# A change to a kernel

A Trainium2 kernel in raw Bass. Each change is traced through the code before it is run; then its result is given, and at the end why.

## The inputs

From the reference program:

~~~python
kernel_name = 'mk_xattn_ffn_d4_seqx_r8_9a5f14'
~~~

The reference program's inputs, by name, type and shape:

~~~text
x: float32 [32, 64, 256]
ctx_2048: float32 [32, 64, 256]
L0_xattn_gamma: float32 []
L0_ffn_gate_w: float32 [704, 256]
L0_ffn_up_w: float32 [704, 256]
L0_ffn_down_w: float32 [256, 704]
L0_ffn_gate_s: float32 [704]
L0_ffn_up_s: float32 [704]
L0_ffn_down_s: float32 [256]
L1_xattn_Wq: float32 [256, 256]
L1_xattn_bq: float32 [256]
L1_xattn_Wkv: float32 [256, 512]
L1_xattn_bkv: float32 [512]
L1_xattn_Wp: float32 [256, 256]
L1_xattn_bp: float32 [256]
L1_ffn_wq: float32 [256, 2048]
L1_ffn_bq: float32 [2048]
L1_ffn_wk: float32 [256, 2048]
L1_ffn_bk: float32 [2048]
L1_ffn_wv: float32 [256, 2048]
L1_ffn_bv: float32 [2048]
L1_ffn_wo: float32 [2048, 256]
L1_ffn_bo: float32 [256]
L1_ffn_ln1_w: float32 [256]
L1_ffn_ln1_b: float32 [256]
L1_ffn_ln2_w: float32 [256]
L1_ffn_ln2_b: float32 [256]
L1_ffn_w_gate: float32 [256, 4]
L1_ffn_we1: float32 [4, 256, 256]
L1_ffn_be1: float32 [4, 256]
L1_ffn_we2: float32 [4, 256, 256]
L1_ffn_be2: float32 [4, 256]
L2_xattn_w_in: float32 [192, 64]
L2_xattn_b_in: float32 [192]
L2_xattn_w_out: float32 [64, 64]
L2_xattn_b_out: float32 [64]
L2_xattn_w_ct: float32 [64, 64]
L2_xattn_b_ct: float32 [64]
L2_ffn_w1: float32 [1024, 256]
L2_ffn_g1: float32 [256]
L2_ffn_w2: float32 [1024, 256]
L2_ffn_g2: float32 [256]
L2_ffn_w3: float32 [256, 1024]
L2_ffn_g3: float32 [1024]
L3_ffn_gate_w: float32 [8, 256]
L3_ffn_w_gate: float32 [8, 256, 176]
L3_ffn_w_up: float32 [8, 256, 176]
L3_ffn_w_down: float32 [8, 176, 256]
L3_ffn_sw_gate: float32 [256, 352]
L3_ffn_sw_up: float32 [256, 352]
L3_ffn_sw_down: float32 [352, 256]
~~~

## The kernel

This version passes the check below. Parts that the changes do not touch are left out, as marked.

~~~python
from contextlib import ExitStack
import concourse.bass as bass
from concourse import mybir
F32 = mybir.dt.float32
BF16 = mybir.dt.bfloat16
I16 = mybir.dt.int16
ALU = mybir.AluOpType
ACT = mybir.ActivationFunctionType
AX = mybir.AxisListType
P = 128
NB, S, D = 32, 64, 256
N_TOK = NB * S
NT = N_TOK // P
DC = D // P
BANK = 512
NBLK = N_TOK // BANK
TPB = BANK // P
EPS_LN = 1e-5
ROUND = 12582912.0
LN255 = 5.541263545158426
class Program:
    ENGINES = ("tensor", "vector", "scalar", "gpsimd", "sync")
    def __init__(self, nc, ctx):
# ... lines 24 to 27 left out
        self.done = {e: ctx.enter_context(nc.semaphore(f"done_{e}")) for e in self.ENGINES[:4]}
        self.count = {}
        self.dma_sems = {}
    def _wait(self, engine, waits):
        stack = list(waits)
        while stack:
# ... lines 34 to 40 left out
            if self.waited[engine].get(name, 0) < value:
                self.waited[engine][name] = value
                self.queue[engine].append(lambda e, s=sem, v=value: e.wait_ge(s, v))
    def run(self, engine, emit, *waits, signal=True):
        self._wait(engine, waits)
# ... lines 46 to 49 left out
        sem = self.done[engine]
        self.count[name] = self.count.get(name, 0) + 1
        self.queue[engine].append(lambda e: emit(e).then_inc(sem, 1))
        return (name, sem, self.count[name])
    def pe(self, emit, *waits, signal=False):
        return self.run("tensor", emit, *waits, signal=signal)
    def dve(self, emit, *waits):
        return self.run("vector", emit, *waits)
    def act(self, emit, *waits):
        return self.run("scalar", emit, *waits)
    def pool(self, emit, *waits):
        return self.run("gpsimd", emit, self.here("gpsimd"), *waits)
    def dma(self, name, out, in_, *waits, queue="sync"):
        if name not in self.dma_sems:
            self.dma_sems[name] = self.ctx.enter_context(self.nc.semaphore(f"dma_{name}"))
        sem = self.dma_sems[name]
        self._wait(queue, waits)
        self.count[name] = self.count.get(name, 0) + 16
        self.queue[queue].append(lambda e: e.dma_start(out, in_).then_inc(sem, 16))
        return (name, sem, self.count[name])
    def here(self, engine):
        name = f"done_{engine}"
        return (name, self.done[engine], self.count[name]) if self.count.get(name) else None
    def everything(self):
        tokens = [(f"done_{e}", s, self.count[f"done_{e}"]) for e, s in self.done.items()
                  if self.count.get(f"done_{e}")]
        return tokens + [(n, s, self.count[n]) for n, s in self.dma_sems.items()]
    def barrier(self):
        for engine in self.ENGINES:
            self._wait(engine, self.everything())
# ... lines 80 to 90 left out
class Ring:
    def __init__(self, views):
        self.slots = [[v, []] for v in views]
        self.n = 0
    def take(self):
        slot = self.slots[self.n % len(self.slots)]
        self.n += 1
        free, slot[1] = slot[1], []
        return slot, free
def build(nc, A, out, upto=8, start=0):
    outer = ExitStack()
    with outer:
        p = Program(nc, outer)
        def sbuf(ctx, name, shape, dt=F32):
            return ctx.enter_context(nc.sbuf_tensor(name, shape, dt))[:]
        psum = outer.enter_context(nc.psum_tensor("psum", [P, 8 * BANK], F32))[:]
        def bank(i, n=1):
            return psum[:, i * BANK:(i + n) * BANK]
        x = sbuf(outer, "x_res", [P, NT, D])
        ctx_nat = sbuf(outer, "ctx_nat", [P, NT, D])
        ident = sbuf(outer, "ident", [P, P])
        ident_b = sbuf(outer, "ident_b", [P, P], BF16)
        ones = sbuf(outer, "ones", [P, P])
        stats = sbuf(outer, "ln_stats", [P, NT, 6])
# ... lines 115 to 140 stand in the diff
            evac_turn[0] += 1
            if evac_turn[0] % 2:
                return p.act(lambda e: e.copy(dst, src), *waits)
            return p.dve(lambda e: e.tensor_copy(dst, src), *waits)
        def transpose_all(src, src_ready, dst, ring, n_chunks=DC, idt=None, cast=None, affine=None):
            idt = ident if idt is None else idt
            done = []
            for b in range(NBLK):
                toks = []
                for c in range(n_chunks):
                    slot, free = ring.take()
                    view = slot[0][:, 0:BANK] if cast is None else slot[0].bitcast(BF16)[:, 0:BANK]
                    for i in range(TPB):
                        t = b * TPB + i
                        last = p.pe(lambda e, t=t, c=c, i=i, view=view: e.transpose(
                            view[:, i * P:(i + 1) * P], src[:, t, c * P:(c + 1) * P], idt),
                            free, src_ready[t], ident_ready, signal=(i == TPB - 1))
                    read = view if cast is None else slot[0].bitcast(cast)[:, 0:BANK]
                    to = dst[:, c, b * BANK:(b + 1) * BANK]
                    if affine is None:
                        ev = evacuate(to, read, last)
                    else:
                        w_col, b_col, col_in = affine
                        ev = p.act(lambda e, to=to, read=read, c=c: e.activation(
                            to, read, ACT.Identity, scale=w_col[:, c:c + 1], bias=b_col[:, c:c + 1]),
                            last, col_in)
                    slot[1] = [ev]
                    toks.append(ev)
                done.append(toks)
            return done
        def split3(src, parts, tmp, *waits):
            a = p.dve(lambda e: e.tensor_copy(parts[0], src), p.here("vector"), *waits)
            a = p.dve(lambda e: e.tensor_tensor(tmp, src, parts[0], ALU.subtract), a)
# ... lines 174 to 218 stand in the diff
                        st = p.dma(f"parts_out{i}{side}", parts_dram[side, t].rearrange("a p d -> p a d"),
                                   parts[i][side], ready[side])
# ... lines 221 to 233 stand in the diff
                        m = p.pe(lambda e, o=o, h=h: e.matmul(
                            o, q_stack[0:MAX_ROW, j, h * P:(h + 1) * P], k_stack[0:MAX_ROW, j, :],
                            start=True, stop=band is None), free, state[t]["loads"],
                            signal=(band is None and h == 1))
                        if band is not None:
                            m = p.pe(lambda e, o=o, h=h: e.matmul(
                                o, ident_b, band[:, h, :], start=False, stop=True),
                                signal=(h == 1))
                    mx = p.dve(lambda e: e.tensor_reduce(
                        nmax[i][:, 2 * j:2 * j + 2], slot[0].rearrange("p (h l) -> p h l", h=2),
                        AX.X, ALU.max, negate=True), m, nmax_free[i])
                    slot[1] = [mx]
                    state[t]["mx"] = mx
# ... lines 247 to 254 stand in the diff
                        m = p.pe(lambda e, a=a: e.transpose(v[:, a * P:(a + 1) * P], np_[:, a, :], ident_b),
                                 free, s, signal=(a == 2))
                    ev = p.dve(lambda e: e.tensor_copy(nt_.rearrange("r a q -> r (a q)"), v), m, nmax_free[i])
                    slot[1] = [ev]
# ... lines 259 to 336 stand in the diff
            for i in range(4):
                last = p.dve(lambda e, i=i: e.tensor_copy(
                    vtm[:, :, :, i, i * HD8:(i + 1) * HD8], v[:, :, :, i, :]), *waits)
            return last
        def layer_0():
# ... lines 342 to 386 stand in the diff
            row = sbuf(ctx_, name, [P, n])
            return row, p.dma(name, row, vec.partition_broadcast(P))
        def loaded(ctx_, name, shape, view):
            buf = sbuf(ctx_, name, shape)
            return buf, p.dma(name, buf, view)
        def wide_ffn(tag, n_rows, ups, down_w, w_in, yT, yT_ready, hidden, finish, routing=None):
            n_tiles = -(-n_rows // P)
            rows = [min(P, n_rows - P * i) for i in range(n_tiles)]
            with ExitStack() as c:
                hT = [sbuf(c, f"{tag}_hT{i}", [P, n_tiles, BANK]) for i in range(2)]
                up_ring = Ring([bank(i) for i in range(6)])
                out_ring = Ring([bank(6), bank(7)])
                h_free = [[], []]
                state = {}
                def up(b):
                    toks = []
                    for i in range(n_tiles):
                        got = []
                        for w in ups:
                            slot, free = up_ring.take()
                            for ch in range(DC):
                                last = p.pe(lambda e, ch=ch, s=slot, w=w, i=i: e.matmul(
                                    s[0][0:rows[i], :], w[:, ch, i * P:i * P + rows[i]],
# ... lines 410 to 412 left out
                            got.append((slot, last))
                        if routing is not None:
                            selector, combT, comb_ready = routing
                            slot, free = up_ring.take()
                            last = p.pe(lambda e, s=slot, i=i: e.matmul(
                                s[0][0:rows[i], :], selector[:, i * P:i * P + rows[i]],
                                combT[:, b * BANK:(b + 1) * BANK], start=True, stop=True),
                                free, comb_ready, signal=True)
                            got.append((slot, last))
                        toks.append(hidden(b, i, rows[i], got, hT[b % 2], h_free[b % 2]))
                    state[b] = toks
                def down(b):
                    for i in range(TPB):
                        t = b * TPB + i
                        slot, free = out_ring.take()
                        for k in range(n_tiles):
                            last = p.pe(lambda e, k=k, i=i, s=slot: e.matmul(
                                s[0][:, 0:D], hT[b % 2][0:rows[k], k, i * P:(i + 1) * P],
                                down_w[0:rows[k], k, :], start=(k == 0), stop=(k == n_tiles - 1)),
                                free, state[b][k], w_in, signal=(k == n_tiles - 1))
                        x_ready[t] = finish(t, slot, last)
# ... lines 434 to 439 left out
            p.barrier()
        def norm_transposed(c, tag, src, src_ready, affine=None):
            yT = sbuf(c, f"{tag}_yT", [P, DC, N_TOK])
            with ExitStack() as c2:
                y = sbuf(c2, f"{tag}_y", [P, NT, D])
                y_ready = layernorm(src, src_ready, y)
                ready = transpose_all(y, y_ready, yT, Ring([bank(i) for i in range(8)]), affine=affine)
                p.barrier()
            return yT, ready
        def route(c, tag, logits, E, softmax_again, *waits):
            pr = sbuf(c, f"{tag}_pr", [P, NT, E])
# ... lines 451 to 455 left out
            a = p.dve(lambda e: e.tensor_reduce(one, logits, AX.X, ALU.max), *waits)
# ... lines 457 to 485 left out
        def routing_stack(c, tag, comb, comb_ready, E, n_rows, selector_dram, always=0):
# ... lines 487 to 489 left out
            with ExitStack() as c2:
                sel32, s_in = loaded(c2, f"{tag}_sel32", [K, n_rows], selector_dram)
                split = sbuf(c2, f"{tag}_split", [P, NT, 3, PART_ROWS], BF16)
                tmp = sbuf(c2, f"{tag}_ctmp", [P, NT, E])
# ... lines 494 to 498 left out
                ring = Ring([bank(0), bank(1)])
                for b in range(NT // 8):
# ... lines 501 to 507 left out
                    done = p.dve(lambda e, b=b, vb=vb: e.tensor_copy(
                        combT[:, b * 8 * P:(b + 1) * 8 * P], vb[0:K, :]), m)
                    slot[1] = [done]
                p.barrier()
            return selector, combT, [done, s_done]
        INTER = A["l1_gate_wT"].shape[1]
        def layer_1():
            with ExitStack() as c:
# ... lines 516 to 525 left out
                def l1_hidden(b, i, r, got, hT, h_free):
                    gate, up_ = got
                    sl, free = silu_buf.take()
                    a = p.act(lambda e: e.activation(sl[0][0:r], gate[0][0][0:r, :], ACT.Silu,
                                                     scale=sc[0:r, 0, i:i + 1]), gate[1], free, s_in)
# ... lines 531 to 549 left out
        NH, HD = 16, 16
        HALF = N_TOK // 2
        def layer_2():
            with ExitStack() as c:
# ... lines 554 to 562 left out
                with ExitStack() as c2:
                    y = sbuf(c2, "l2_y", [P, NT, D])
                    y_ready = layernorm(x, x_ready, y)
# ... lines 566 to 573 left out
                    bv_in = p.dma("l2_bv", bv_col, A["w_l2_bv"])
                    ring = Ring([bank(i) for i in range(8)])
# ... lines 576 to 581 left out
                    for ch in range(DC):
                        evs = []
                        for b in range(NBLK):
# ... lines 585 to 590 left out
                            ev = p.act(lambda e, ch=ch, b=b, s=slot: e.activation(
                                vT[:, ch, b * BANK:(b + 1) * BANK], s[0], ACT.Identity,
                                bias=bv_col[:, ch:ch + 1]), m, bv_in)
# ... lines 594 to 684 left out
                p.barrier()
# ... lines 686 to 796 left out
                p.barrier()
# ... lines 798 to 827 left out
            p.barrier()
# ... lines 829 to 836 left out
        def layer_3_attention(h3, h3_ready):
            H3, HD3, HALF3 = 16, 128, 64
            with ExitStack() as c:
# ... lines 840 to 851 left out
                bv_row, bv_in = broadcast_row(c, "l3_bv", A["L1_ffn_bv"], H3 * HD3)
# ... lines 853 to 883 left out
                def project(b, h):
                    got = {}
                    for s_, bias in (("q", bq), ("k", bk)):
# ... lines 887 to 893 left out
                        bc, bfree = by_cos.take()
                        out_, ofree = rot[s_].take()
                        for lo in (0, HALF3):
                            hi = HALF3 - lo
                            a1 = p.act(lambda e, lo=lo, hi=hi, s=slot, sw=sw, bias=bias: e.activation(
                                sw[0][hi:hi + HALF3], s[0][lo:lo + HALF3], ACT.Identity,
                                bias=bias[lo:lo + HALF3, h:h + 1]), m, sfree, cols_in)
# ... lines 901 to 941 left out
                def attend3(n):
# ... lines 943 to 950 left out
                    pt, pfree = pT.take()
                    ev = p.act(lambda e: e.copy(pt[0], slot[0]), m, pfree)
                    slot[1] = [ev]
                    v_, v_toks = st3[n]["v"]
                    slot2, free2 = att_ring.take()
                    for i in range(TPB):
                        m = p.pe(lambda e, i=i: e.matmul(
                            slot2[0][:, i * P:(i + 1) * P], v_[0][:, i, (h % 4) * HD3:(h % 4 + 1) * HD3],
                            pt[0][:, i * P:(i + 1) * P], start=True, stop=True),
                            free2, ev, v_toks, signal=(i == TPB - 1))
# ... lines 961 to 963 left out
                    ev = p.act(lambda e: e.copy(o_[0], slot2[0]), m, ofree)
# ... lines 965 to 1003 left out
            p.barrier()
        def layer_3_mixture(h3, h3_ready):
            with ExitStack() as c:
# ... lines 1007 to 1011 left out
                cols, cols_in = loaded(c, "l3_cols_b", list(A["w_l3_cols"].shape), A["w_l3_cols"])
                be1 = cols[:, 40:48]
                be2_row, be2_in = broadcast_row(c, "l3_be2", A["w_l3_be2"], E3 * D)
                yT, yT_ready = norm_transposed(c, "l3b", h3, h3_ready, affine=(cols[:, 4:6], cols[:, 6:8], cols_in))
                logits = bank(0)[:, 0:NT * E3].rearrange("p (t e) -> p t e", e=E3)
# ... lines 1017 to 1024 left out
                def l3_hidden(b, i, r, got, hT, h_free):
                    up_, weight = got
                    sl, free = act_buf.take()
                    a = p.act(lambda e: e.activation(sl[0], up_[0][0], ACT.Gelu, bias=be1[:, i:i + 1]),
                              up_[1], free, cols_in)
# ... lines 1030 to 1035 left out
                def l3_finish(t, slot, last):
                    a = p.pool(lambda e: e.tensor_tensor(x[:, t, :], x[:, t, :], h3[:, t, :], ALU.add),
                               h3_ready[t])
                    a = p.dve(lambda e: e.tensor_tensor(x[:, t, :], x[:, t, :], slot[0][:, 0:D], ALU.add), a, last)
                    slot[1] = [a]
                    for e_ in range(E3):
                        a = p.dve(lambda e, e_=e_: e.scalar_tensor_tensor(
                            x[:, t, :], be2_row[:, e_ * D:(e_ + 1) * D], comb[:, t, e_:e_ + 1], x[:, t, :],
                            ALU.mult, ALU.add), a, be2_in)
                    return a
                wide_ffn("l3", E3 * I3, [we1], we2, [w1_in, w2_in], yT, yT_ready, l3_hidden, l3_finish, routing)
        if start <= 3 < upto:
            layer_3()
        def layer_4():
            with ExitStack() as c:
                y = sbuf(c, "l4_y", [P, NT, D])
                bd, bd_in = loaded(c, "l4_bd", [P, 5, P], A["w_l4_bd"])
                cols, cols_in = loaded(c, "l4_cols", [P, 4], A["w_l4_cols"])
                bv_row, bv_in = broadcast_row(c, "l4_bv", A["w_l4_bv"], P)
# ... lines 1055 to 1078 stand in the diff
                            s[0][:, h * P:(h + 1) * P], y[:, t, h * P:(h + 1) * P], bd[:, 2, :],
                            start=True, stop=True), sfree, signal=(h == 1))
                    v = slot[0][:, 0:D].rearrange("p (c g i d) -> p c g i d", c=2, g=4, i=4)
                    r = bv_row.rearrange("p (g i d) -> p g i d", g=4, i=4)
# ... lines 1083 to 1111 stand in the diff
            H5 = A["w_l5_w1T"].shape[1]
            HC = H5 // P
            with ExitStack() as c:
                wq5 = [sbuf(c, f"l5_wq{i}", [P, DC, H5] if i < 2 else [P, HC, D], BF16) for i in range(3)]
                consts5 = sbuf(c, "l5_consts", [P, 3, 6])
                g_row = [broadcast_row(c, f"l5_g{i + 1}", A[f"L2_ffn_g{i + 1}"], D if i < 2 else H5)
                         for i in range(3)]
                ring = Ring([bank(i) for i in range(8)])
                with ExitStack() as c2:
                    for i in range(3):
# ... lines 1122 to 1125 left out
                        a = p.dve(lambda e, k=k, f=flat: e.tensor_reduce(
                            k[:, 0:1], f, AX.X, ALU.add, apply_absolute_value=True), w_in)
                        slot, free = ring.take()
# ... lines 1129 to 1133 left out
                        a1 = p.dve(lambda e, k=k: e.tensor_scalar(k[:, 2:3], k[:, 1:2], 1e-8, None, ALU.add), a)
                        a1 = p.dve(lambda e, k=k: e.reciprocal(k[:, 2:3], k[:, 2:3]), a1)
                        a2 = p.dve(lambda e, k=k: e.tensor_scalar(k[:, 3:4], k[:, 1:2], -1.0, 1.0,
                                                                  ALU.mult, ALU.add), a)
                        a2 = p.dve(lambda e, k=k: e.reciprocal(k[:, 3:4], k[:, 3:4]), a2)
                        a2 = p.dve(lambda e, k=k: e.tensor_scalar(k[:, 4:5], k[:, 1:2], 1.0, None, ALU.add), a2)
                        a2 = p.dve(lambda e, k=k: e.tensor_tensor(k[:, 4:5], k[:, 4:5], k[:, 3:4], ALU.mult), a2)
                        t_ = p.act(lambda e, f=flat, k=k: e.activation(f, f, ACT.Tanh, scale=k[:, 2:3]), a1)
                        l_ = p.act(lambda e, k=k: e.activation(k[:, 5:6], k[:, 4:5], ACT.Ln), a2)
                        p.dve(lambda e, k=k: e.tensor_scalar(k[:, 5:6], k[:, 5:6], 0.5, None, ALU.mult), l_)
                        a = p.dve(lambda e, f=flat: e.tensor_scalar(f, f, ROUND, -ROUND, ALU.add, ALU.add), t_)
                        w_ready = p.dve(lambda e, i=i, f=flat: e.tensor_copy(
                            wq5[i].rearrange("p c h -> p (c h)"), f), a)
                    p.barrier()
# ... lines 1148 to 1153 left out
                with ExitStack() as c2:
# ... lines 1155 to 1157 left out
                    y_ready = layernorm(x, x_ready, y)
                    for t in range(NT):
                        a = p.act(lambda e, t=t: e.activation(z[0][:, t, :], y[:, t, :], ACT.Square,
                                                              accum_out=ss[:, t:t + 1]), y_ready[t])
# ... lines 1162 to 1184 left out
                    p.barrier()
# ... lines 1186 to 1210 left out
                p.barrier()
# ... lines 1212 to 1218 left out
                for t in range(NT):
# ... lines 1220 to 1241 left out
                    ev = p.act(lambda e, s=slot, hq=hq: e.copy(
# ... lines 1243 to 1245 left out
                    for k in range(HC):
                        m = p.pe(lambda e, k=k, s=slot, hq=hq: e.matmul(
                            s[0][:, 0:D], hq[0][:, k, :], wq5[2][:, k, :], start=(k == 0), stop=(k == HC - 1)),
                            free, ev, signal=(k == HC - 1))
# ... lines 1250 to 1254 left out
            p.barrier()
        if start <= 5 < upto:
            layer_5()
        def layer_6():
            with ExitStack() as c:
                y = sbuf(c, "l6_y", [P, NT, D])
                y_ready = layernorm(x, x_ready, y)
                vT6 = Ring([sbuf(c, f"l6_vT{i}", [P, DC, P]) for i in range(2)])
                score6 = Ring([sbuf(c, f"l6_score{i}", [P, DC, D]) for i in range(3)])
                ring = Ring([bank(i) for i in range(6)])
                o_ring = Ring([bank(6), bank(7)])
                for t in range(NT):
                    slot, free = ring.take()
                    for ch in range(DC):
                        m = p.pe(lambda e, t=t, ch=ch, s=slot: e.transpose(
                            s[0][:, ch * P:(ch + 1) * P], ctx_nat[:, t, ch * P:(ch + 1) * P], ident),
                            free, ctx_in, ident_in, signal=(ch == 1))
# ... lines 1272 to 1299 left out
            p.barrier()
# ... lines 1301 to 1343 left out
        def store_all():
            for t in range(NT):
                out_sem.append(p.dma("out", out.rearrange("b s d -> (b s) d")[t * P:(t + 1) * P, :],
# ... lines 1347 to 1364 left out
    ch = np.arange(D)
    band = np.where(np.abs(ch[:, None] - ch[None, :]) <= 64, 0.0, -3e38).astype(np.float32)
    band = np.ascontiguousarray(band.reshape(2, P, D).transpose(1, 0, 2))
# ... lines 1368 to 1389 left out
    cols = [columns(a.pop("L1_ffn_" + n)) for n in ("ln1_w", "ln1_b", "ln2_w", "ln2_b", "bq", "bk")]
# ... lines 1391 to 1404 left out
    cols = [b_in[0:S], b_in[S:2 * S], a.pop("L2_xattn_b_out"), a.pop("L2_xattn_b_ct")]
# ... lines 1406 to 1429 left out
~~~

## The check

Each version is built for the chip and then run in the instruction-level simulator with its race detector on. The run must end, and the outputs must be finite and agree with the reference within bounds. A version can fail by a data race, a semaphore race, a deadlock, NaN or inf, wrong values, a read of memory that it has not written, or a refusal by the build. The simulator fills memory that was never written with NaN and refuses most reads of bytes that still belong to an earlier tile. The race detector takes semaphore waits and drains, with what follows from them, as order. Queue order serves between TensorE's matmuls and transposes, except in the row-tile case below; on another engine it does not order a compute instruction's write after an earlier compute instruction's read, whatever the distance. It also counts as data races, when nothing orders them, two engines on one PSUM bank and 32-partition quadrant, reads included; two matmuls from different row tiles of one tiling mode into one bank and quadrant; and two Pool instructions in which different Q7 cores both read or both write the same 16 partitions, the cores being counted from each operand's start partition. A wait on an engine's compute instruction covers its earlier compute instructions. Most reads of SBUF or PSUM bytes last written under another tensor's name are refused, padding included.

## Change 1, to the kernel above

~~~diff
--- before.py
+++ after.py
@@ -115,26 +115,42 @@
         moments = sbuf(outer, "ln_moments", [P, NT, 2])
         std = sbuf(outer, "ln_std", [P, NT])
         rstd = sbuf(outer, "ln_rstd", [P, NT])
-        x_in = p.dma("x_in", x, A["x"].rearrange("b s d -> (b s) d").rearrange("(t p) d -> p t d", p=P))
-        ctx_in = p.dma("ctx_in", ctx_nat,
-                       A["ctx_2048"].rearrange("b s d -> (b s) d").rearrange("(t p) d -> p t d", p=P))
+        LOAD = 4
+        x_ready, ctx_ready = [], []
+        for name, dst, ready in (("x", x, x_ready), ("ctx_2048", ctx_nat, ctx_ready)):
+            rows = A[name].rearrange("b s d -> (b s) d").rearrange("(t p) d -> p t d", p=P)
+            for g in range(0, NT, LOAD):
+                ready += [p.dma(f"{name}_in{g}", dst[:, g:g + LOAD], rows[:, g:g + LOAD])] * LOAD
+        ctx_in = list(ctx_ready)
         ident_in = p.dma("ident_in", ident, A["c_ident"])
         ident_ready = p.dve(lambda e: e.tensor_copy(ident_b, ident), ident_in)
         ones_ready = p.pool(lambda e: e.memset(ones, 1.0))
-        x_ready = [x_in] * NT
-        def layernorm(src, src_ready, dst):
-            for t in range(NT):
-                s = p.dve(lambda e, t=t: e.bn_stats(stats[:, t, :], src[:, t, :]), src_ready[t])
-            for t in range(NT):
-                m = p.dve(lambda e, t=t: e.bn_aggr(moments[:, t, :], stats[:, t, :]), s)
-            v = p.dve(lambda e: e.tensor_scalar(std, moments[:, :, 1], EPS_LN, None, ALU.add), m)
-            v = p.act(lambda e: e.activation(std, std, ACT.Sqrt), v)
-            v = p.dve(lambda e: e.reciprocal(rstd, std), v)
+        def layernorm(src, src_ready, dst, gain=1.0):
+            GROUP = 4
             done = []
-            for t in range(NT):
-                done.append(p.dve(lambda e, t=t: e.tensor_scalar(
-                    dst[:, t, :], src[:, t, :], moments[:, t, 0:1], rstd[:, t:t + 1],
-                    ALU.subtract, ALU.mult), v))
+            pending = None
+            for g in range(0, NT + GROUP, GROUP):
+                if g < NT:
+                    for t in range(g, g + GROUP):
+                        s = p.dve(lambda e, t=t: e.bn_stats(stats[:, t, :], src[:, t, :]), src_ready[t])
+                    for t in range(g, g + GROUP):
+                        m = p.dve(lambda e, t=t: e.bn_aggr(moments[:, t, :], stats[:, t, :]), s)
+                    v = p.dve(lambda e, g=g: e.tensor_scalar(
+                        std[:, g:g + GROUP], moments[:, g:g + GROUP, 1], EPS_LN, None, ALU.add), m)
+                    v = p.act(lambda e, g=g: e.activation(
+                        std[:, g:g + GROUP], std[:, g:g + GROUP], ACT.Sqrt), v)
+                    new = (g, v)
+                if pending is not None:
+                    h, v = pending
+                    v = p.dve(lambda e, h=h: e.reciprocal(rstd[:, h:h + GROUP], std[:, h:h + GROUP]), v)
+                    if gain != 1.0:
+                        v = p.dve(lambda e, h=h: e.tensor_scalar(
+                            rstd[:, h:h + GROUP], rstd[:, h:h + GROUP], gain, None, ALU.mult), v)
+                    for t in range(h, h + GROUP):
+                        done.append(p.dve(lambda e, t=t: e.tensor_scalar(
+                            dst[:, t, :], src[:, t, :], moments[:, t, 0:1], rstd[:, t:t + 1],
+                            ALU.subtract, ALU.mult), v))
+                pending = new
             return done
         evac_turn = [0]
         def evacuate(dst, src, *waits):
@@ -174,45 +190,55 @@
             a = p.dve(lambda e: e.tensor_copy(parts[1], tmp), a)
             a = p.dve(lambda e: e.tensor_tensor(tmp, tmp, parts[1], ALU.subtract), a)
             return p.dve(lambda e: e.tensor_copy(parts[2], tmp), a)
+        def split3_pool(src, parts, tmp, *waits):
+            p.pool(lambda e: e.tensor_copy(parts[0], src), *waits)
+            p.pool(lambda e: e.tensor_tensor(tmp, src, parts[0], ALU.subtract))
+            p.pool(lambda e: e.tensor_copy(parts[1], tmp))
+            return p.pool(lambda e: e.tensor_tensor(parts[2], tmp, parts[1], ALU.subtract))
         HD8 = 8
         NH8 = P // HD8
         Q_PART = [0, 0, 1, 0, 1, 2]
         K_PART = [0, 1, 0, 2, 1, 0]
         MAX_ROW = 96
-        def small_head_attention(tag, make_qk, vt_ready, vt_masked, band, finish):
+        ZERO_ROW = 32
+        N_STACK = 4
+        CLOSE_DELAY = 3
+        def small_head_attention(tag, prepare, make_qk, vt_ready, vt_masked, band, finish):
             with ExitStack() as c:
                 stacks = [[sbuf(c, f"{tag}_q_stack{i}", [P, NH8, D], BF16),
-                           sbuf(c, f"{tag}_k_stack{i}", [P, NH8, D], BF16)] for i in range(3)]
+                           sbuf(c, f"{tag}_k_stack{i}", [P, NH8, D], BF16)] for i in range(N_STACK)]
                 parts = [[sbuf(c, f"{tag}_parts{i}{s}", [P, 3, D], BF16) for s in "qk"] for i in range(2)]
                 tmp = sbuf(c, f"{tag}_split_tmp", [P, D])
+                max_tmp = sbuf(c, f"{tag}_max_tmp", [P, 2 * NH8])
                 nmax = [sbuf(c, f"{tag}_nmax{i}", [P, 2 * NH8]) for i in range(2)]
                 nmax_p = [sbuf(c, f"{tag}_nmaxp{i}", [P, 3, 2 * NH8], BF16) for i in range(2)]
                 nmax_t = [sbuf(c, f"{tag}_nmaxt{i}", [2 * NH8, 3, P], BF16) for i in range(2)]
-                probs = Ring([sbuf(c, f"{tag}_probs{i}", [P, 2, 2 * D]) for i in range(4)])
+                probs = Ring([sbuf(c, f"{tag}_probs{i}", [P, 2, 2 * D]) for i in range(6)])
                 ones_m = sbuf(c, f"{tag}_ones_m", [P, 4, 4 * HD8])
-                recip = sbuf(c, f"{tag}_recip", [P, D])
+                recip = Ring([sbuf(c, f"{tag}_recip{i}", [P, D]) for i in range(2)])
                 parts_dram = nc.dram_tensor(f"{tag}_parts_dram", [2, NT, 3, P, D], BF16).ap()
                 max_dram = nc.dram_tensor(f"{tag}_max_dram", [NT, 3, NH8 * D], BF16).ap()
                 zeroed = []
                 for q_stack, k_stack in stacks:
-                    p.pool(lambda e, q=q_stack: e.memset(q, 0.0))
-                    z = p.pool(lambda e, k=k_stack: e.memset(k, 0.0))
-                    zeroed.append(p.pool(lambda e, k=k_stack: e.memset(k[MAX_ROW:P], 1.0), z))
+                    zq = p.pool(lambda e, q=q_stack: e.memset(q[ZERO_ROW:P], 0.0))
+                    zk = p.dve(lambda e, k=k_stack: e.memset(k[ZERO_ROW:P], 0.0))
+                    zeroed.append([zq, p.dve(lambda e, k=k_stack: e.memset(k[MAX_ROW:P], 1.0), zk)])
                 z = p.pool(lambda e: e.memset(ones_m, 0.0))
                 for i in range(4):
                     ones_m_ready = p.pool(lambda e, i=i: e.memset(
                         ones_m[:, i, i * HD8:(i + 1) * HD8], 1.0), z)
-                score_ring = Ring([bank(0), bank(1)])
-                st_ring = Ring([bank(2, 2), bank(4, 2)])
+                prepare()
+                score_ring = Ring([bank(0), bank(1), bank(2)])
+                st_ring = Ring([bank(3), bank(4), bank(5)])
                 out_ring = Ring([bank(6), bank(7)])
                 order = [g * 4 + i for i in range(4) for g in range(4)]
-                stack_free = [[], [], []]
+                stack_free = [[] for _ in range(N_STACK)]
                 parts_free = [[], []]
                 nmax_free = [[], []]
                 state = {}
                 def load(t):
                     i = t % 2
-                    ready = make_qk(t, parts[i], tmp, parts_free[i], score_ring)
+                    ready = yield from make_qk(t, parts[i], tmp, parts_free[i], score_ring)
                     loads = []
                     parts_free[i] = []
                     for side in range(2):
@@ -221,13 +247,15 @@
                         parts_free[i].append(st)
                         for r, part in enumerate((Q_PART, K_PART)[side]):
                             src = parts_dram[side, t, part].rearrange("(j i) d -> i j d", i=HD8)
-                            ld = p.dma(f"stack_in{t % 3}{side}", stacks[t % 3][side][HD8 * r:HD8 * (r + 1)],
-                                       src, st, zeroed[t % 3], stack_free[t % 3])
+                            ld = p.dma(f"stack_in{t % N_STACK}{side}",
+                                       stacks[t % N_STACK][side][HD8 * r:HD8 * (r + 1)],
+                                       src, st, zeroed[t % N_STACK], stack_free[t % N_STACK])
                         loads.append(ld)
-                    state[t] = {"loads": loads}
+                    state[t]["loads"] = loads
+                    yield
                 def scores(t, j):
                     i = t % 2
-                    q_stack, k_stack = stacks[t % 3]
+                    q_stack, k_stack = stacks[t % N_STACK]
                     slot, free = score_ring.take()
                     for h in range(2):
                         o = slot[0][:, h * D:(h + 1) * D]
@@ -247,8 +275,9 @@
                 def maxima(t):
                     i = t % 2
                     np_, nt_ = nmax_p[i], nmax_t[i]
-                    s = split3(nmax[i], [np_[:, a, :] for a in range(3)], tmp[:, 0:2 * NH8],
+                    s = split3(nmax[i], [np_[:, a, :] for a in range(3)], max_tmp,
                                state[t]["mx"], nmax_free[i])
+                    yield
                     slot, free = score_ring.take()
                     v = slot[0].bitcast(BF16)[0:2 * NH8, 0:3 * P]
                     for a in range(3):
@@ -259,78 +288,94 @@
                     o = p.dma(f"max_out{i}", max_dram[t].rearrange("a (r q) -> r a q", q=P), nt_, ev)
                     nmax_free[i] = [o]
                     state[t]["max_in"] = p.dma(
-                        f"max_in{t % 3}", stacks[t % 3][0][MAX_ROW:MAX_ROW + 3].rearrange("a j d -> a (j d)"),
-                        max_dram[t], o, stack_free[t % 3])
+                        f"max_in{t % N_STACK}",
+                        stacks[t % N_STACK][0][MAX_ROW:MAX_ROW + 3].rearrange("a j d -> a (j d)"),
+                        max_dram[t], o, stack_free[t % N_STACK])
+                    yield
                 def pair(t, n):
                     i = t % 2
-                    q_stack, k_stack = stacks[t % 3]
-                    slot, free = st_ring.take()
+                    q_stack, k_stack = stacks[t % N_STACK]
+                    pr, pfree = probs.take()
                     for a in range(2):
+                        slot, free = st_ring.take()
                         j = order[2 * n + a]
                         for h in range(2):
-                            o = slot[0][:, (2 * a + h) * D:(2 * a + h + 1) * D]
+                            o = slot[0][:, h * D:(h + 1) * D]
                             m = p.pe(lambda e, o=o, h=h, j=j: e.matmul(
                                 o, k_stack[0:MAX_ROW + 3, j, h * P:(h + 1) * P],
                                 q_stack[0:MAX_ROW + 3, j, :], start=True, stop=band is None),
-                                free, state[t]["max_in"], signal=(band is None and a == 1 and h == 1))
+                                free, state[t]["max_in"], signal=(band is None and h == 1))
                             if band is not None:
                                 m = p.pe(lambda e, o=o, h=h: e.matmul(
                                     o, ident_b, band[:, h, :], start=False, stop=True),
-                                    signal=(a == 1 and h == 1))
-                    pr, pfree = probs.take()
-                    ex = p.act(lambda e: e.activation(pr[0].rearrange("p a n -> p (a n)"), slot[0], ACT.Exp),
-                               m, pfree)
-                    slot[1] = [ex]
+                                    signal=(h == 1))
+                        ex = p.act(lambda e, a=a, s=slot: e.activation(pr[0][:, a, :], s[0], ACT.Exp), m, pfree)
+                        slot[1] = [ex]
                     state[t].setdefault("pairs", []).append((pr, ex))
                     state[t]["st_done"] = m
-                def values(t, quad):
-                    if quad == 0:
+                def values(t, quad, h):
+                    if quad == 0 and h == 0:
                         state[t]["out"] = out_ring.take()
                     slot, free = state[t]["out"]
                     (pr0, ex0), (pr1, ex1) = state[t]["pairs"][2 * quad:2 * quad + 2]
                     vt = vt_masked(t)
-                    for h in range(2):
-                        for what in range(2):
-                            for g in range(4):
-                                pr = (pr0, pr1)[g // 2][0]
-                                lhs = vt[:, h, g, quad, :] if what == 0 else ones_m[:, quad, :]
-                                first = quad == 0 and h == 0 and what == 0
-                                m = p.pe(lambda e, g=g, pr=pr, lhs=lhs, what=what, h=h, first=first: e.matmul(
-                                    slot[0][32 * g:32 * g + 32, what * D:(what + 1) * D], lhs,
-                                    pr[:, g % 2, h * D:(h + 1) * D], start=first,
-                                    stop=(quad == 3 and h == 1), skip_group_check=True,
-                                    tile_position=(0, 32 * g)),
-                                    free, ex0, ex1, vt_ready(t), ones_m_ready,
-                                    signal=(h == 1 and what == 1 and g == 3))
-                    pr0[1] = [m]
-                    pr1[1] = [m]
-                    state[t]["pv"] = m
-                recip_free = []
+                    for what in range(2):
+                        for g in range(4):
+                            pr = (pr0, pr1)[g // 2][0]
+                            lhs = vt[:, h, g, quad, :] if what == 0 else ones_m[:, quad, :]
+                            first = quad == 0 and h == 0 and what == 0
+                            m = p.pe(lambda e, g=g, pr=pr, lhs=lhs, what=what, first=first: e.matmul(
+                                slot[0][32 * g:32 * g + 32, what * D:(what + 1) * D], lhs,
+                                pr[:, g % 2, h * D:(h + 1) * D], start=first,
+                                stop=(quad == 3 and h == 1), skip_group_check=True,
+                                tile_position=(0, 32 * g)),
+                                free, ex0, ex1, state[t]["vt"], ones_m_ready,
+                                signal=(h == 1 and what == 1 and g == 3))
+                    if h == 1:
+                        pr0[1] = [m]
+                        pr1[1] = [m]
+                        state[t]["pv"] = m
                 def close(t):
+                    for _ in range(CLOSE_DELAY):
+                        yield
                     slot = state[t]["out"][0]
-                    r = p.dve(lambda e: e.reciprocal(recip, slot[0][:, D:2 * D]), state[t]["pv"], p.here("vector"),
-                              list(recip_free))
-                    a = p.dve(lambda e: e.tensor_tensor(recip, slot[0][:, 0:D], recip, ALU.mult), r)
+                    recip_, rfree = recip.take()
+                    r = p.dve(lambda e: e.reciprocal(recip_[0], slot[0][:, D:2 * D]), state[t]["pv"], rfree)
+                    yield
+                    a = p.dve(lambda e: e.tensor_tensor(recip_[0], slot[0][:, 0:D], recip_[0], ALU.mult), r)
                     slot[1] = [a]
-                    recip_free[:] = [finish(t, recip, a, score_ring)]
-                load(0)
-                for t in range(NT + 1):
-                    if t + 1 < NT:
-                        load(t + 1)
-                    for n in range(NH8 // 2):
+                    yield
+                    yield from finish(t, recip_, a, score_ring)
+                per_tile = NH8 // 2
+                lead = per_tile + per_tile // 2
+                lag = per_tile + per_tile // 2
+                background = []
+                for g in range(-lead, NT * per_tile + lag + 2 * per_tile):
+                    t, n = divmod(g + lead, per_tile)
+                    if n == 0 and t < NT:
+                        state[t] = {}
+                        background.append(load(t))
+                    t, n = divmod(g, per_tile)
+                    if 0 <= t < NT:
+                        scores(t, 2 * n)
+                        scores(t, 2 * n + 1)
+                        if n == per_tile - 1:
+                            background.append(maxima(t))
+                    if g - lag >= 0:
+                        t, n = divmod(g - lag - 3, per_tile)
+                        if 0 <= t < NT:
+                            values(t, n // 2, n % 2)
+                            if n == per_tile - 1:
+                                background.append(close(t))
+                        t, n = divmod(g - lag, per_tile)
                         if t < NT:
-                            scores(t, 2 * n)
-                            scores(t, 2 * n + 1)
-                        if t >= 1:
-                            pair(t - 1, n)
-                            if n % 2 == 1 and n >= 3:
-                                values(t - 1, n // 2 - 1)
-                    if t >= 1:
-                        values(t - 1, 3)
-                        stack_free[(t - 1) % 3] = [state[t - 1]["st_done"]]
-                        close(t - 1)
-                    if t < NT:
-                        maxima(t)
+                            pair(t, n)
+                            if n == 0:
+                                state[t]["vt"] = vt_ready(t)
+                            if n == per_tile - 1:
+                                stack_free[t % N_STACK] = [state[t]["st_done"]]
+                    background = [task for task in background if next(task, "ended") != "ended"]
+                assert not background
             p.barrier()
         def masked_values(vtm, src_bank, *waits):
             v = src_bank.rearrange("p (c g i d) -> p c g i d", c=2, g=4, i=4)
@@ -342,45 +387,33 @@
             with ExitStack() as c:
                 gamma = sbuf(c, "gamma", [P, 1])
                 gamma_in = p.dma("gamma_in", gamma, A["L0_xattn_gamma"].partition_broadcast(P))
-                vtm = [sbuf(c, f"l0_vtm{i}", [P, 2, 4, 4, 32]) for i in range(2)]
+                N_VT = 4
+                vtm = [sbuf(c, f"l0_vtm{i}", [P, 2, 4, 4, 32]) for i in range(N_VT)]
                 vtm_zero = [p.pool(lambda e, v=v: e.memset(v, 0.0)) for v in vtm]
                 y = sbuf(c, "l0_y", [P, NT, D])
-                y_ready = layernorm(x, x_ready, y)
-                vt_state = {}
+                y_ready, vt_ready, vt_free = [], {}, {}
                 def l0_qk(t, parts, tmp, free, ring):
-                    q = p.dve(lambda e: e.tensor_scalar(y[:, t, :], y[:, t, :], HD8 ** -0.5, None, ALU.mult),
-                              y_ready[t])
-                    q = split3(y[:, t, :], [parts[0][:, a, :] for a in range(3)], tmp, q, free)
-                    k = split3(ctx_nat[:, t, :], [parts[1][:, a, :] for a in range(3)], tmp, q, ctx_in, free)
+                    q = split3_pool(y[:, t, :], [parts[0][:, a, :] for a in range(3)], tmp, y_ready[t], free)
+                    k = split3_pool(ctx_nat[:, t, :], [parts[1][:, a, :] for a in range(3)], tmp, ctx_ready[t])
+                    slot, free = ring.take()
+                    for ch in range(DC):
+                        m = p.pe(lambda e, ch=ch: e.transpose(
+                            slot[0][:, ch * P:(ch + 1) * P], ctx_nat[:, t, ch * P:(ch + 1) * P], ident),
+                            free, ctx_ready[t], ident_in, signal=(ch == 1))
+                    slot[1] = [masked_values(vtm[t % N_VT], slot[0][:, 0:D], m, vtm_zero[t % N_VT],
+                                             vt_free.get(t - N_VT))]
+                    vt_ready[t] = slot[1][0]
+                    yield
                     return [q, k]
-                vt_ctx = sbuf(c, "l0_vt_all", [P, NT, D])
-                tr_ring = Ring([bank(i) for i in range(8)])
-                for t in range(NT):
-                    slot, free = tr_ring.take()
-                    for ch in range(DC):
-                        m = p.pe(lambda e, t=t, ch=ch, s=slot: e.transpose(
-                            s[0][:, ch * P:(ch + 1) * P], ctx_nat[:, t, ch * P:(ch + 1) * P], ident),
-                            free, ctx_in, ident_in, signal=(ch == 1))
-                    ev = evacuate(vt_ctx[:, t, :], slot[0][:, 0:D], m)
-                    slot[1] = [ev]
-                    vt_state[t] = ev
-                vt_made = {}
-                def l0_vt(t):
-                    return vtm[t % 2]
-                def l0_vt_ready(t):
-                    if t not in vt_made:
-                        vt_made[t] = masked_values(vtm[t % 2], vt_ctx[:, t, :], vt_state[t], vtm_zero[t % 2],
-                                                   l0_free[t % 2])
-                    return vt_made[t]
-                l0_free = [[], []]
-                p.barrier()
                 def l0_finish(t, att, ready, ring):
-                    l0_free[t % 2] = [ready]
+                    vt_free[t] = ready
                     done = p.dve(lambda e: e.scalar_tensor_tensor(
-                        x[:, t, :], att, gamma[:, 0:1], x[:, t, :], ALU.mult, ALU.add), ready, gamma_in)
+                        x[:, t, :], att[0], gamma[:, 0:1], x[:, t, :], ALU.mult, ALU.add), ready, gamma_in)
+                    att[1] = [done]
                     x_ready[t] = done
-                    return done
-                small_head_attention("l0", l0_qk, l0_vt_ready, l0_vt, None, l0_finish)
+                    yield
+                small_head_attention("l0", lambda: y_ready.extend(layernorm(x, x_ready, y, gain=HD8 ** -0.5)),
+                                     l0_qk, lambda t: vt_ready[t], lambda t: vtm[t % N_VT], None, l0_finish)
         if start <= 0 < upto:
             layer_0()
         def broadcast_row(ctx_, name, vec, n):
@@ -1055,24 +1088,31 @@
                 band32, band_in = loaded(c, "l4_band32", [P, 2, D], A["c_band"])
                 band = sbuf(c, "l4_band", [P, 2, D], BF16)
                 band_ready = p.act(lambda e: e.copy(band, band32), band_in)
-                vtm = [sbuf(c, f"l4_vtm{i}", [P, 2, 4, 4, 32]) for i in range(3)]
+                N_VT = 4
+                vtm = [sbuf(c, f"l4_vtm{i}", [P, 2, 4, 4, 32]) for i in range(N_VT)]
                 vtm_zero = [p.pool(lambda e, v=v: e.memset(v, 0.0)) for v in vtm]
-                qk = sbuf(c, "l4_qk", [P, D])
-                gated = sbuf(c, "l4_gated", [P, D])
-                y_ready = layernorm(x, x_ready, y)
-                vt_tok, vt_free = {}, {}
+                qk = Ring([sbuf(c, f"l4_qk{i}", [P, D]) for i in range(2)])
+                gated = Ring([sbuf(c, f"l4_gated{i}", [P, D]) for i in range(2)])
+                q_bias = sbuf(c, "l4_q_bias", [P, 1])
+                q_bias_ready = p.dve(lambda e: e.tensor_scalar(
+                    q_bias, cols[:, 0:1], HD8 ** -0.5, None, ALU.mult), cols_in)
+                y_ready, vt_tok, vt_free = [], {}, {}
                 def l4_qk(t, parts, tmp, free, ring):
                     ready = []
-                    for s_ in range(2):
+                    for s_, (scale, bias) in enumerate(((HD8 ** -0.5, q_bias), (1.0, cols[:, 1:2]))):
                         slot, sfree = ring.take()
                         m = p.pe(lambda e, s=slot, s_=s_: e.matmul(
                             s[0][:, 0:D], bd[:, s_, :], y[:, t, :], start=True, stop=True),
                             sfree, y_ready[t], bd_in, band_ready, signal=True)
-                        a = p.dve(lambda e, s=slot, s_=s_: e.tensor_scalar(
-                            qk, s[0][:, 0:D], cols[:, s_:s_ + 1], HD8 ** -0.5 if s_ == 0 else 1.0,
-                            ALU.add, ALU.mult), m, cols_in, p.here("vector"))
+                        buf, bfree = qk.take()
+                        a = p.act(lambda e, s=slot, b=buf, scale=scale, bias=bias: e.activation(
+                            b[0], s[0][:, 0:D], ACT.Identity, scale=scale, bias=bias),
+                            m, cols_in, q_bias_ready, bfree)
                         slot[1] = [a]
-                        ready.append(split3(qk, [parts[s_][:, k, :] for k in range(3)], tmp, a, free))
+                        a = split3_pool(buf[0], [parts[s_][:, k, :] for k in range(3)], tmp, a, free)
+                        buf[1] = [a]
+                        ready.append(a)
+                        yield
                     slot, sfree = ring.take()
                     for h in range(2):
                         m = p.pe(lambda e, s=slot, h=h: e.matmul(
@@ -1083,29 +1123,36 @@
                     for i in range(4):
                         for h in range(2):
                             a = p.dve(lambda e, i=i, h=h: e.tensor_tensor(
-                                vtm[t % 3][:, h, :, i, i * HD8:(i + 1) * HD8], v[:, h, :, i, :], r[:, :, i, :],
-                                ALU.add), m, bv_in, vtm_zero[t % 3], vt_free.get(t - 3))
+                                vtm[t % N_VT][:, h, :, i, i * HD8:(i + 1) * HD8], v[:, h, :, i, :], r[:, :, i, :],
+                                ALU.add), m, bv_in, vtm_zero[t % N_VT], vt_free.get(t - N_VT))
                     slot[1] = [a]
                     vt_tok[t] = a
+                    yield
                     return ready
                 def l4_finish(t, att, ready, ring):
                     vt_free[t] = ready
                     slot, free = ring.take()
-                    m = p.pe(lambda e, s=slot: e.matmul(s[0][:, 0:D], bd[:, 3, :], att, start=True, stop=True),
+                    m = p.pe(lambda e: e.matmul(slot[0][:, 0:D], bd[:, 3, :], att[0], start=True, stop=True),
                              free, ready, signal=True)
-                    a = p.act(lambda e, s=slot: e.activation(gated, s[0][:, 0:D], ACT.Relu, bias=cols[:, 2:3]),
-                              m, p.here("tensor"))
+                    att[1] = [m]
+                    g_, gfree = gated.take()
+                    a = p.act(lambda e: e.activation(g_[0], slot[0][:, 0:D], ACT.Relu, bias=cols[:, 2:3]),
+                              m, gfree)
                     slot[1] = [a]
-                    a = p.dve(lambda e: e.tensor_tensor(gated, gated, ctx_nat[:, t, :], ALU.mult), a)
-                    slot, free = ring.take()
-                    m2 = p.pe(lambda e, s=slot: e.matmul(s[0][:, 0:D], bd[:, 4, :], gated, start=True, stop=True),
-                              free, a, signal=True)
-                    a = p.dve(lambda e, s=slot: e.scalar_tensor_tensor(
-                        x[:, t, :], s[0][:, 0:D], cols[:, 3:4], x[:, t, :], ALU.add, ALU.add), m2)
-                    slot[1] = [a]
+                    yield
+                    a = p.dve(lambda e: e.tensor_tensor(g_[0], g_[0], ctx_nat[:, t, :], ALU.mult), a)
+                    yield
+                    slot2, free2 = ring.take()
+                    m2 = p.pe(lambda e: e.matmul(slot2[0][:, 0:D], bd[:, 4, :], g_[0], start=True, stop=True),
+                              free2, a, signal=True)
+                    g_[1] = [m2]
+                    a = p.dve(lambda e: e.scalar_tensor_tensor(
+                        x[:, t, :], slot2[0][:, 0:D], cols[:, 3:4], x[:, t, :], ALU.add, ALU.add), m2)
+                    slot2[1] = [a]
                     x_ready[t] = a
-                    return m
-                small_head_attention("l4", l4_qk, lambda t: vt_tok[t], lambda t: vtm[t % 3], band, l4_finish)
+                    yield
+                small_head_attention("l4", lambda: y_ready.extend(layernorm(x, x_ready, y)), l4_qk,
+                                     lambda t: vt_tok[t], lambda t: vtm[t % N_VT], band, l4_finish)
         if start <= 4 < upto:
             layer_4()
         def layer_5():
~~~

### Trace

1. Hunks in order.
 - x and ctx load in groups of four tiles, with per-group semaphores. `layernorm` is grouped and takes `gain`.
 - `split3_pool` is new, `N_STACK = 4`, `probs` has 6 slots, `recip` is a ring of 2, and `max_tmp` is new. The memsets start at row 32.
 - `score_ring` is banks 0-2, `st_ring` banks 3-5, `out_ring` banks 6-7.
 - `load`, `maxima` and `close` become generators, driven by one step loop over g.
 - Layer 0 gets `N_VT = 4` buffers `vtm`, filled inside `l0_qk`. Layer 4 gets four `vtm` and rings for `qk` and `gated`.

2. Loads: each group has its own name and semaphore, with one DMA and a count of 16. `ready +=` gives 16 entries. `ctx_in` is now a list, and waits are already passed as nested lists (`state[t]["loads"]`). This is sound.

3. For g=0 the group's statistics run while `pending` is still None. For g=4 the statistics of 4..7 run, then the group h=0 is normalised after its own Sqrt token. For g=16 `g < NT` is false and h=12 is finished. The trip gives 16 tokens in order. `reciprocal` waits on v, and the gain step waits on that. `tensor_scalar` waits on the last v, and bn_aggr of the group lies before it through m and the Sqrt. This closes.

4. Split: each `p.pool` adds `self.here("gpsimd")`, so the Pool chain waits on its predecessor, which the Trainium skill's GPSIMD page asks for between cores. Side k shares `tmp`, and the chain orders that too. The parts are freed by `parts_free[i]`, waited on by the first Pool instruction. This closes.

5. Memset `q[ZERO_ROW:P]`: it covers partitions 32..127, 96 of them. Rows 0..47 come from six DMAs of 8 rows, 48..95 stay zero, 96..98 take the maxima, and k gets ones there. Every row read, 0..98, is written. Is a start at 32 with 96 partitions legal? The Trainium skill does not give a limit for that pair, so some doubt of a build refusal remains.

6. Loop numbers: NH8 = 128 // 8 = 16, so `per_tile` = 8 and `lead` = `lag` = 12. For tile t: load starts at g = 8t-12, scores run at 8t..8t+7, pair n at 8t+12+n, values n at 8t+15+n. `close` is appended at 8t+22.

7. Stacks: `stack_free[t % 4]` is set at pair n=7, g = 8t+19. Tile t+4's stack DMAs are issued on load's second advance in layer 0, g = 8t+21. 21 is after 19, so the token exists. In layer 4 they come at 8t+23. Maxima: `max_in` appears at 8t+8, before pair at 8t+12.

8. Probs: pair number k is taken at g=k+12 and reused at k+18. Its release, at values h=1, comes at 2q+16 for k=2q or 2q+1, which is before reuse. `out_ring`: the slot is released in close's mult at 8t+26, and tile t+2 takes it at 8t+31. `recip`: released at finish, 8t+27, taken again at 8t+41. All three hold.

9. `vtm` in layer 0: `masked_values(vtm[t % N_VT], ..., vt_free.get(t - N_VT))` runs before the first `yield` of `l0_qk`, at g = 8t-12. Is `vt_free[t-4]` recorded by then? `l0_finish` for t-4 runs after three delay yields and two more, at 8(t-4)+27 = 8t-5. That is later than 8t-12, so `.get` returns None and no wait is made on the old tile's reads.

10. Does anything else order it? Take t=4. At g=20 the body emits values(0, n=5), then load(4) emits the transposes and the four DVE copies into `vtm[0]`. Those copies wait on m, a PE token issued after values n=0..5, so these reads are covered. At g=21 values(0, n=6) is emitted and at g=22 n=7. These are quad 3, h=0 and h=1, and read `vt[:, h, g, quad, :]` of `vtm[0]`. Their waits are `free, ex0, ex1, state[t]["vt"], ones_m_ready`, and `state[0]["vt"]` is the old token. Tile 0 thus reads quad 3 while, or after, tile 4 overwrites it.

11. Could another wait put the copies before n=6, leaving only wrong values? The copies' token is the release of the `score_ring` slot taken at g=20. At g=21 the two score takes use the other two of three slots, whose tokens are older. The copies' slot is waited on only at g=22. Between them PE waits at g=21 on nothing newer from DVE: `maxima` runs at g=7 or 0 mod 8, and close(0) is appended only at g=22. The Pool splits and stack DMAs do not wait on these copies. So the write of block i=3 and the n=6 read are unordered in both directions. The n=7 read is ordered after the write and takes tile 4's values.

12. Layer 4: there the vt block is reached on the third advance, g = 8t-10, after values(t-4, n=7) of that same step. The matmul token m is later in the PE queue and so covers those reads, although `vt_free.get` is again None. `qk` and `gated` are released within their rings before reuse. The q bias is scaled before the fused scale, which matches (x+b)·s.

13. Length: the last close starts at g = 142 and ends by about 151, inside the range end of 155, so the assert holds. Growth of stacks, probs and `vtm` leaves layer 0 near 165 KiB by the printed buffers, below about 208 KiB.

14. Weighing: the layer 0 reuse of `vtm` is certain from t=4 on, and wrong values follow behind it. The race between the DVE copies of tile t and the PE reads of quad 3 of tile t-4 should be reported first. The 96-partition memset at start 32 is the only rival, as a build refusal. The forecast is a data race.

Verdict before the run: it fails with a data race (chance of passing: 4 in 100).

### Result

The version was refused by the build.

~~~text
AssertionError: Memset output 0 (l0_k_stack0) accesses 96 partitions starting at partition 32; an SBUF/PSUM operand of a non-DMA instruction must start at partition 0 (up to 128 partitions), 64 (up to 64) or 32 or 96 (up to 32)
  line 87, in emit: block.vector(play("vector"))
  line 84, in steps: step(e)
  line 52, in <lambda>: self.queue[engine].append(lambda e: emit(e).then_inc(sem, 1))
  line 224, in <lambda>: zk = p.dve(lambda e, k=k_stack: e.memset(k[ZERO_ROW:P], 0.0))
~~~

## Trying a fix

Step 5 raised this doubt: `k[ZERO_ROW:P]` is the refused 96 partitions from 32, on `l0_k_stack0`; its `q` twin matches. `ZERO_ROW = 0` makes both full. Steps 9 and 10 hold separately: layer 0 reuses `vtm` before quad 3 is read, so it needs a fifth buffer.

~~~diff
--- before.py
+++ after.py
@@ -201,5 +201,5 @@
         K_PART = [0, 1, 0, 2, 1, 0]
         MAX_ROW = 96
-        ZERO_ROW = 32
+        ZERO_ROW = 0
         N_STACK = 4
         CLOSE_DELAY = 3
@@ -388,5 +388,5 @@
                 gamma = sbuf(c, "gamma", [P, 1])
                 gamma_in = p.dma("gamma_in", gamma, A["L0_xattn_gamma"].partition_broadcast(P))
-                N_VT = 4
+                N_VT = 5
                 vtm = [sbuf(c, f"l0_vtm{i}", [P, 2, 4, 4, 32]) for i in range(N_VT)]
                 vtm_zero = [p.pool(lambda e, v=v: e.memset(v, 0.0)) for v in vtm]
~~~

Memsets start at 0 or 96, and the stack DMAs already wait for them. With five buffers, tile t-5 is last read at g = 8t-18 and its `vt_free` entry exists from 8t-13, before the copies at 8t-12. The fifth buffer adds 4 KiB, about 169 KiB in layer 0. Layer 4 still fits four, since its copies come at 8t-10. The remaining risk is a fault that the build refusal hid elsewhere in the new schedule. Chance of passing: 86 in 100.

The patched version passed the check.

The run confirms that the two edits together satisfy the check (the patched version was not run on a chip). It does not prove either alone: the `vtm` race follows from the code, and the fifth buffer was not tested separately. The patch cures both faults. It gives up leaving rows 0 to 31 uncleared and 4 KiB in layer 0. Neither of these was run: memsets over `[32:64]` and `[64:P]` would be another place to cure the refusal, and two yields before the transposes in `l0_qk` another place to cure the race.

## Why change 1 failed

The rule that decides comes from the build's message: the start partition of a non-DMA operand limits how many partitions it may span, and a start at 32 leaves room for only one group of 32. Before the change, `e.memset(q, 0.0)` and `e.memset(k, 0.0)` cleared whole stacks from partition 0, and `k[MAX_ROW:P]` fitted its start at 96. The stack loads may start at rows such as 8, because they are DMAs, and they wait on `zeroed`, so clearing the low rows first is safe.

On a chip. The build refuses this version, so no program exists and nothing reaches a chip.

The trace in hindsight. Step 5 had the right line and counted "32..127, 96 of them", but left the legality as "some doubt", and step 14 ranked it as a mere rival. The start limit was never settled, although a build refusal comes before any race. The printed code gave the warning: whole-tile memsets from 0 were replaced by a wide span from 32, while the kept `k[MAX_ROW:P]` is a narrow span from 96.

Steps 9 to 11 recount correctly. Tile 4's copies are emitted at g=20, quad 3 of tile 0 is read at g=21 and 22, and `vt_free[0]` is set only at g=27. No run reached that second fault, since the failing version was never simulated. In the patched version tile 5 is the next to use tile 0's buffer. It loads at g=28, so its copies find `vt_free[0]` and wait on a token that follows all of tile 0's reads.

To carry over. When a change gives a memset or other compute operand a new partition slice, check start and count against the start rule (0: 128, 64: 64, 32 or 96: 32) before looking for races, because the build refuses it first.
